# A change to a kernel

A Trainium2 kernel in raw Bass. Each change is traced through the code before it is run; then its result is given, and at the end why.

## The inputs

From the reference program:

~~~python
kernel_name = 'mk_xattn_seq_d1_seqx_r2_d3dc25'
_drawn_inputs = setup_inputs
def setup_inputs(seed: int=0):
    np.random.seed(seed)
    _w = jnp.asarray
    def _rec_inputs():
        import jax
        import jax.numpy as jnp
        _rk = jax.random.key(seed)
        x = -0.0003929 + 0.9999 * jax.random.normal(jax.random.fold_in(_rk, 1), (8, 512, 1024), jnp.float32)
        _lenS = 512 - jax.random.randint(jax.random.fold_in(_rk, 7), (8,), 0, max(1, 512 // 4) + 1, jnp.int32)
        _lenS2 = 512 - jax.random.randint(jax.random.fold_in(_rk, 8), (8,), 0, max(1, 512 // 4) + 1, jnp.int32)
        _ctx_2048P = jax.random.normal(jax.random.fold_in(_rk, 11), (8, 16, 1024), jnp.float32)
        _ctx_2048c = jax.random.dirichlet(jax.random.fold_in(_rk, 511), 0.3 * jnp.ones((16,), jnp.float32), (8, 512))
        _ctx_2048t = jnp.einsum('bsk,bkd->bsd', _ctx_2048c, _ctx_2048P)
        _ctx_2048t = _ctx_2048t * jax.lax.rsqrt(jnp.mean(jnp.square(_ctx_2048t)) + 1e-12) * 0.953939
        ctx_2048 = 2.81802e-05 + 1.00001 * (_ctx_2048t + 0.3 * jax.random.normal(jax.random.fold_in(_rk, 611), (8, 512, 1024), jnp.float32))
        return (x, ctx_2048)
    x, ctx_2048 = _rec_inputs()
    def _L0_xattn_setup():
        import jax, jax.numpy as jnp
        import numpy as np
        B, C1, C2, N = (8, 512, 512, 1024)
        D = C2 // 8
        key = jax.random.key(seed)
        ks = jax.random.split(key, 8)
        s1 = 1.0 / np.sqrt(C1)
        s2 = 1.0 / np.sqrt(C2)
        return {'x1': jax.random.normal(ks[0], (B, C1, N), jnp.float32), 'x2': jax.random.normal(ks[1], (B, C2, N), jnp.float32), 'Wq': jax.random.uniform(ks[2], (D, C1), jnp.float32, -s1, s1), 'bq': jax.random.uniform(ks[3], (D,), jnp.float32, -s1, s1), 'Wk': jax.random.uniform(ks[4], (D, C2), jnp.float32, -s2, s2), 'bk': jax.random.uniform(ks[5], (D,), jnp.float32, -s2, s2), 'Wv': jax.random.uniform(ks[6], (C1, C2), jnp.float32, -s2, s2), 'bv': jax.random.uniform(ks[7], (C1,), jnp.float32, -s2, s2)}
    _L0_xattn_all = _L0_xattn_setup()
    _L0_xattn_in = {k: v for k, v in _L0_xattn_all.items() if k in ('Wq', 'bq', 'Wk', 'bk', 'Wv', 'bv')}
    del _L0_xattn_all
    return {'x': x, 'ctx_2048': ctx_2048, 'L0_xattn_Wq': _L0_xattn_in['Wq'], 'L0_xattn_bq': _L0_xattn_in['bq'], 'L0_xattn_Wk': _L0_xattn_in['Wk'], 'L0_xattn_bk': _L0_xattn_in['bk'], 'L0_xattn_Wv': _L0_xattn_in['Wv'], 'L0_xattn_bv': _L0_xattn_in['bv']}
def setup_inputs(seed=0):
    import zlib
    import numpy as np
    out = dict(_drawn_inputs(seed))
    spreads = {}
    factors = {'L0_xattn_bq': 2.746, 'L0_xattn_bk': 8.0}
    for name, (base, spread) in spreads.items():
        noise = np.random.default_rng([zlib.crc32(name.encode()), seed]).standard_normal(out[name].shape)
        drawn = base * np.exp(spread * noise) if base else spread * noise
        out[name] = jnp.asarray(drawn.astype(out[name].dtype))
    for name, factor in factors.items():
        out[name] = (out[name] * factor).astype(out[name].dtype)
    return out
~~~

## The kernel

This version passes the check below.

~~~python
from contextlib import ExitStack
import concourse.bass as bass
from concourse import mybir
F32 = mybir.dt.float32
F32R = mybir.dt.float32r
ACT = mybir.ActivationFunctionType
ALU = mybir.AluOpType
AX_X = mybir.AxisListType.X
B, C, N, D = 8, 512, 1024, 64
P = 128
KT = C // P
CT = C // P
MT = N // P
HALVES = 2
NH = N // HALVES
NT = NH // P
ST = HALVES * NT
OG = HALVES * CT
ACC = MT + OG
BANKS = 4
OUTS = 4
Q = 32
NQ = P // Q
PAIRS = MT // 2
DVE_PAIRS = PAIRS // 2 + PAIRS
MOVED = NQ * NQ * 16
def build(nc, x1_d, x2_d, wq_d, bq_d, wk_d, bk_d, wv_d, bv_d, out_d):
    with ExitStack() as ctx:
        def sb(name, shape, dt):
            return ctx.enter_context(nc.sbuf_tensor(name, shape, dt))
        def psum(name, shape):
            return ctx.enter_context(nc.psum_tensor(name, shape, F32))
        def sem(name):
            return ctx.enter_context(nc.semaphore(name))
        stage = sb("stage", [P, KT, N], F32)
        xs_hi = sb("xs_hi", [P, KT, N], F32R)
        xs_lo = sb("xs_lo", [P, KT, N], F32R)
        vt_hi = sb("vt_hi", [P, MT, C], F32R)
        vt_lo = sb("vt_lo", [P, MT, C], F32R)
        probs = sb("probs", [P, 2, N], F32)
        blocks = sb("blocks", [P, N // Q, NT, Q], F32)
        pt_raw = sb("pt_raw", [P, MT, NH], F32)
        pt_hi = sb("pt_hi", [P, MT, NH], F32R)
        pt_lo = sb("pt_lo", [P, MT, NH], F32R)
        q_st = sb("q_st", [P, N], F32R)
        k_hh = sb("k_hh", [P, N], F32R)
        k_ll = sb("k_ll", [P, N], F32R)
        cross = sb("cross", [D, N], F32)
        full = sb("full", [D, N], F32)
        o_sb = sb("o_sb", [P, OUTS, NH], F32)
        wv_hi = sb("wv_hi", [P, KT, C], F32R)
        wv_lo = sb("wv_lo", [P, KT, C], F32R)
        wq_s = sb("wq_s", [P, KT, P], F32R)
        wk_s = sb("wk_s", [P, KT, P], F32R)
        ident = sb("ident", [P, P], F32)
        bias_q = sb("bias_q", [D, 1], F32)
        bias_k = sb("bias_k", [D, 1], F32)
        bias_v = sb("bias_v", [P, CT], F32)
        negmax = sb("negmax", [P, ST], F32)
        rowsum = sb("rowsum", [P, ST], F32)
        inv = sb("inv", [P, ST], F32)
        wv_raw = pt_raw[:, 0:KT, :]
        wq_raw = pt_raw[:, KT, 0:KT * D].rearrange("p (k d) -> p k d", d=D)
        wk_raw = pt_raw[:, KT, KT * D:2 * KT * D].rearrange("p (k d) -> p k d", d=D)
        x0_raw = blocks[:].rearrange("p (k a) t r -> p k (a t r)", k=KT)
        x0_hi = pt_hi[:].rearrange("p (k a) n -> p k (a n)", k=KT)
        x0_lo = pt_lo[:].rearrange("p (k a) n -> p k (a n)", k=KT)
        acc_ps = psum("acc_ps", [P, BANKS, NH])
        s_ps = psum("s_ps", [P, 2, 2, NH])
        s_wk = sem("s_wk")
        s_wq = sem("s_wq")
        s_bk = sem("s_bk")
        s_bqv = sem("s_bqv")
        s_wv = [sem(f"s_wv_{k}") for k in range(KT)]
        s_x0 = [sem(f"s_x0_{k}") for k in range(KT)]
        s_in = [sem(f"s_in_{k}") for k in range(KT)]
        s_res = [sem(f"s_res_{i}") for i in range(OUTS)]
        s_out = [sem(f"s_out_{i}") for i in range(OUTS)]
        s_moved = sem("s_moved")
        s_zero = sem("s_zero")
        s_ident = sem("s_ident")
        s_wkhi = sem("s_wkhi")
        s_wklo = sem("s_wklo")
        s_wqhi = sem("s_wqhi")
        s_wqlo = sem("s_wqlo")
        s_wvhi = sem("s_wvhi")
        s_wvlo = sem("s_wvlo")
        s_x1hi = sem("s_x1hi")
        s_x1lo_e = sem("s_x1lo_e")
        s_x1lo_o = sem("s_x1lo_o")
        s_x2hi = sem("s_x2hi")
        s_x2lo = sem("s_x2lo")
        s_x2lo_last = sem("s_x2lo_last")
        s_q = sem("s_q")
        s_k = sem("s_k")
        s_qcross = sem("s_qcross")
        s_kcross = sem("s_kcross")
        s_qsum = sem("s_qsum")
        s_ksum = sem("s_ksum")
        s_qhi = sem("s_qhi")
        s_qlo = sem("s_qlo")
        s_khi = sem("s_khi")
        s_klo = sem("s_klo")
        s_s = sem("s_s")
        s_max = sem("s_max")
        s_exp = sem("s_exp")
        s_inv = sem("s_inv")
        s_norm = sem("s_norm")
        s_blk = sem("s_blk")
        s_phi = sem("s_phi")
        s_plo = sem("s_plo")
        s_plo_odd = sem("s_plo_odd")
        s_used = sem("s_used")
        s_v = sem("s_v")
        s_vhi = sem("s_vhi")
        s_o = sem("s_o")
        s_acc = sem("s_acc")
        block = ctx.enter_context(nc.Block())
        def turned(t):
            return s_ps[:, t % 2, :, :].rearrange("p a (m r) -> p (a m) r", r=Q)
        def pt_tile(pt, t):
            return pt.rearrange("p m (i t r) -> p t (m i) r", i=NQ, t=NT)[:, t, :, :]
        def half_of(b, h):
            return b * HALVES + h
        @block.sync
        def _(sp):
            def load(src, b, k):
                sp.dma_start(stage[:, k, :], src[b, k * P:(k + 1) * P, :]).then_inc(s_in[k], 16)
            def residual(b, h, c):
                sp.dma_start(o_sb[:, c, :],
                             x1_d[b, c * P:(c + 1) * P, h * NH:(h + 1) * NH]).then_inc(s_res[c], 16)
            def next_residual(b, h, c):
                sp.wait_ge(s_out[c], half_of(b, h) * 16)
                residual(b, h, c)
            def store(b, h, c):
                sp.wait_ge(s_acc, b * ACC + BANKS + MT + h * CT + c + 1)
                sp.dma_start(out_d[b, c * P:(c + 1) * P, h * NH:(h + 1) * NH],
                             o_sb[:, c, :]).then_inc(s_out[c], 16)
            def move(b, h, quadrants=range(NQ)):
                if 0 in quadrants:
                    sp.wait_ge(s_blk, half_of(b, h) * NT + NT)
                for i in quadrants:
                    src = blocks[i * Q:(i + 1) * Q, :, :, :].rearrange("p (m j) t r -> p j m (t r)", j=NQ)
                    for j in range(NQ):
                        sp.dma_start(pt_raw[j * Q:(j + 1) * Q, :, i * P:(i + 1) * P],
                                     src[:, j, :, :]).then_inc(s_moved, 16)
            def next_x2(b, k):
                sp.wait_ge((s_x1lo_e, s_x1lo_o)[k % 2], b * 2 + k // 2 + 1)
                load(x2_d, b, k)
            def batch(b, last):
                nb = b + 1
                if not last:
                    for k in range(KT - 1):
                        sp.wait_ge(s_x2lo, b * (KT - 1) + k + 1)
                        load(x1_d, nb, k)
                    sp.wait_ge(s_x2lo_last, b + 1)
                    load(x1_d, nb, KT - 1)
                move(b, 1, range(0, 2))
                if not last:
                    next_x2(nb, 0)
                move(b, 1, range(2, NQ))
                if not last:
                    for k in range(1, KT):
                        next_x2(nb, k)
                store(b, 0, 0)
                store(b, 0, 1)
                next_residual(b, 1, 0)
                for c in (2, 3):
                    store(b, 0, c)
                    next_residual(b, 1, c - 1)
                store(b, 1, 0)
                next_residual(b, 1, 3)
                for c in range(1, CT):
                    store(b, 1, c)
                    if not last:
                        next_residual(nb, 0, c - 1)
                if not last:
                    move(nb, 0)
                    next_residual(nb, 0, CT - 1)
            for k in range(KT):
                load(x2_d, 0, k)
                if k == 0:
                    sp.dma_start(wk_raw, wk_d.rearrange("(k p) d -> p k d", p=P)).then_inc(s_wk, 16)
            for k in range(KT):
                sp.dma_start(wv_raw[:, k, :], wv_d[k * P:(k + 1) * P, :]).then_inc(s_wv[k], 16)
            sp.dma_start(wq_raw, wq_d.rearrange("(k p) d -> p k d", p=P)).then_inc(s_wq, 16)
            for k in range(KT):
                sp.dma_start(x0_raw[:, k, :], x1_d[0, k * P:(k + 1) * P, :]).then_inc(s_x0[k], 16)
                if k == 0:
                    sp.dma_start(bias_k[:], bk_d.rearrange("(d a) -> d a", a=1)).then_inc(s_bk, 16)
            sp.dma_start(bias_q[:], bq_d.rearrange("(d a) -> d a", a=1)).then_inc(s_bqv, 16)
            sp.dma_start(bias_v[:], bv_d.rearrange("(p c) -> p c", p=P)).then_inc(s_bqv, 16)
            for c in range(CT):
                residual(0, 0, c)
            with sp.Fori(0, B - 1) as b:
                batch(b, False)
            batch(B - 1, True)
            for i in range(OUTS):
                sp.wait_ge(s_out[i], 16 * B * HALVES)
        @block.gpsimd
        def _(pool):
            def low(out, src, hi):
                return nc.gpsimd.tensor_tensor(out, src, hi.bitcast(F32), ALU.subtract)
            nc.gpsimd.memset(ident[:], 0.0).then_inc(s_zero, 1)
            pool.wait_ge(s_zero, 1)
            nc.gpsimd.affine_select(out=ident[:], in_=ident[:], compare_op=ALU.not_equal, fill=1.0, base=0,
                                    pattern=[[-1, P]], channel_multiplier=1).then_inc(s_ident, 1)
            pool.wait_ge(s_wqhi, 1)
            low(wq_s[:, :, D:2 * D], wq_raw, wq_s[:, :, 0:D]).then_inc(s_wqlo, 1)
            for k in (0, 2):
                pool.wait_ge(s_x1hi, k + 1)
                low(x0_lo[:, k, :], x0_raw[:, k, :], x0_hi[:, k, :]).then_inc(s_x1lo_e, 1)
            def p_lo(b, j):
                pool.wait_ge(s_phi, half_of(b, 0) * PAIRS + j + 1)
                low(pt_lo[:, 2 * j:2 * j + 2, :], pt_raw[:, 2 * j:2 * j + 2, :],
                    pt_hi[:, 2 * j:2 * j + 2, :]).then_inc(s_plo_odd, 1)
            with pool.Fori(0, B - 1) as b:
                for k in (0, 2):
                    pool.wait_ge(s_x1hi, b * KT + KT + k + 1)
                    low(xs_lo[:, k, :], stage[:, k, :], xs_hi[:, k, :]).then_inc(s_x1lo_e, 1)
                for k in range(KT - 1):
                    pool.wait_ge(s_x2hi, b * KT + KT + k + 1)
                    low(xs_lo[:, k, :], stage[:, k, :], xs_hi[:, k, :]).then_inc(s_x2lo, 1)
                p_lo(b + 1, 1)
                p_lo(b + 1, 3)
        @block.scalar
        def _(act):
            def copy(out, in_):
                return nc.scalar.activation(out, in_, ACT.Copy)
            def round_x1(b, k):
                act.wait_ge(s_in[k], b * 32)
                copy(xs_hi[:, k, :], stage[:, k, :]).then_inc(s_x1hi, 1)
            def round_x2(b, k):
                act.wait_ge(s_in[k], b * 32 + 16)
                copy(xs_hi[:, k, :], stage[:, k, :]).then_inc(s_x2hi, 1)
            def cross_rows(slot):
                return copy(cross[:], s_ps[D:2 * D, slot, :, :].rearrange("p a n -> p (a n)"))
            def q_cross(b):
                act.wait_ge(s_q, b + 1)
                cross_rows(0).then_inc(s_qcross, 1)
            def q_high(b):
                act.wait_ge(s_qsum, b + 1)
                copy(q_st[0:D, :], full[:]).then_inc(s_qhi, 1)
            def k_cross(b):
                act.wait_ge(s_k, b + 1)
                cross_rows(1).then_inc(s_kcross, 1)
            def k_high(b):
                act.wait_ge(s_ksum, b + 1)
                for half in range(2):
                    copy(k_hh[half * D:(half + 1) * D, :], full[:]).then_inc(s_khi, 1)
            def exp(b, t, first=False):
                act.wait_ge(s_max, b * ST + t + 1)
                if not first:
                    act.wait_ge(s_blk, b * ST + t - 1)
                nc.scalar.activation(probs[:, t % 2, :], s_ps[:, t % 2, :, :].rearrange("p a n -> p (a n)"),
                                     ACT.Exp, bias=negmax[:, t:t + 1],
                                     accum_out=rowsum[:, t:t + 1]).then_inc(s_exp, 1)
            def v_hi(b, m):
                act.wait_ge(s_v, b * MT + m + 1)
                copy(vt_hi[:, m, :], acc_ps[:, m % BANKS, :]).then_inc(s_vhi, 1)
            def p_hi(b, h, j):
                if j == 0:
                    act.wait_ge(s_moved, half_of(b, h) * MOVED)
                if j < PAIRS - 1:
                    act.wait_ge(s_used, half_of(b, h) * (PAIRS - 1) - (PAIRS - 1) + j + 1)
                else:
                    act.wait_ge(s_o, half_of(b, h) * CT)
                copy(pt_hi[:, 2 * j:2 * j + 2, :], pt_raw[:, 2 * j:2 * j + 2, :]).then_inc(s_phi, 1)
            def v_phase(b):
                v_hi(b, 1)
                exp(b, 4)
                v_hi(b, 2)
                exp(b, 5)
                v_hi(b, 3)
                p_hi(b, 0, 0)
                p_hi(b, 0, 1)
                v_hi(b, 4)
                p_hi(b, 0, 2)
                p_hi(b, 0, 3)
                v_hi(b, 5)
                exp(b, 6)
                v_hi(b, 6)
                v_hi(b, 7)
            def batch(b, last):
                nb = b + 1
                if not last:
                    round_x1(nb, 0)
                    round_x1(nb, 1)
                exp(b, 7)
                if not last:
                    round_x1(nb, 2)
                    round_x1(nb, 3)
                    q_cross(nb)
                    round_x2(nb, 0)
                    q_high(nb)
                p_hi(b, 1, 0)
                if not last:
                    round_x2(nb, 1)
                p_hi(b, 1, 1)
                if not last:
                    round_x2(nb, 2)
                p_hi(b, 1, 2)
                p_hi(b, 1, 3)
                if not last:
                    round_x2(nb, 3)
                if last:
                    return
                k_cross(nb)
                k_high(nb)
                for t in range(NT):
                    exp(nb, t)
                v_hi(nb, 0)
                v_phase(nb)
            def first_p_hi(t):
                act.wait_ge(s_blk, t + 1)
                copy(pt_tile(pt_hi, t), turned(t)).then_inc(s_phi, 1)
            for k in range(KT):
                act.wait_ge(s_in[k], 16)
                copy(xs_hi[:, k, :], stage[:, k, :]).then_inc(s_x2hi, 1)
                if k == 0:
                    act.wait_ge(s_wk, 16)
                    copy(wk_s[:, :, 0:D], wk_raw).then_inc(s_wkhi, 1)
            for k in range(KT):
                act.wait_ge(s_wv[k], 16)
                copy(wv_hi[:, k, :], wv_raw[:, k, :]).then_inc(s_wvhi, 1)
            k_cross(0)
            act.wait_ge(s_wq, 16)
            copy(wq_s[:, :, 0:D], wq_raw).then_inc(s_wqhi, 1)
            for k in range(KT):
                if k == KT - 1:
                    v_hi(0, 0)
                act.wait_ge(s_x0[k], 16)
                copy(x0_hi[:, k, :], x0_raw[:, k, :]).then_inc(s_x1hi, 1)
            v_hi(0, 1)
            k_high(0)
            q_cross(0)
            v_hi(0, 2)
            q_high(0)
            v_hi(0, 3)
            exp(0, 0, first=True)
            exp(0, 1, first=True)
            v_hi(0, 4)
            first_p_hi(0)
            first_p_hi(1)
            v_hi(0, 5)
            exp(0, 2)
            exp(0, 3)
            v_hi(0, 6)
            first_p_hi(2)
            first_p_hi(3)
            exp(0, 4)
            v_hi(0, 7)
            exp(0, 5)
            exp(0, 6)
            with act.Fori(0, B - 1) as b:
                batch(b, False)
            batch(B - 1, True)
        @block.vector
        def _(dve):
            def sub(out, a, hi):
                return nc.vector.tensor_tensor(out, a, hi.bitcast(F32), ALU.subtract)
            def join(bias, slot):
                return nc.vector.scalar_tensor_tensor(
                    out=full[:], in0=s_ps[0:D, slot, :, :].rearrange("p a n -> p (a n)"), scalar=bias[:, 0:1],
                    in1=cross[:], op0=ALU.add, op1=ALU.add)
            def q_sum(b):
                dve.wait_ge(s_qcross, b + 1)
                join(bias_q, 0).then_inc(s_qsum, 1)
            def q_low(b):
                dve.wait_ge(s_qhi, b + 1)
                sub(q_st[D:2 * D, :], full[:], q_st[0:D, :]).then_inc(s_qlo, 1)
            def k_sum(b):
                dve.wait_ge(s_kcross, b + 1)
                join(bias_k, 1).then_inc(s_ksum, 1)
            def k_low(b):
                for half in range(2):
                    dve.wait_ge(s_khi, b * 2 + half + 1)
                    sub(k_ll[half * D:(half + 1) * D, :], full[:], k_hh[0:D, :]).then_inc(s_klo, 1)
            def low_x1(b, k):
                dve.wait_ge(s_x1hi, b * KT + k + 1)
                sub(xs_lo[:, k, :], stage[:, k, :], xs_hi[:, k, :]).then_inc(s_x1lo_o, 1)
            def low_x2(b, k):
                dve.wait_ge(s_x2hi, b * KT + k + 1)
                return sub(xs_lo[:, k, :], stage[:, k, :], xs_hi[:, k, :])
            def neg_max(b, t):
                dve.wait_ge(s_s, b * ST + t + 1)
                nc.vector.tensor_reduce(negmax[:, t:t + 1], s_ps[:, t % 2, :, :].rearrange("p a n -> p (a n)"),
                                        AX_X, ALU.max, negate=True).then_inc(s_max, 1)
            def normalise(b, t):
                dve.wait_ge(s_exp, b * ST + t + 1)
                nc.vector.reciprocal(inv[:, t:t + 1], rowsum[:, t:t + 1]).then_inc(s_inv, 1)
                dve.wait_ge(s_inv, b * ST + t + 1)
                nc.vector.tensor_scalar(probs[:, t % 2, :], probs[:, t % 2, :], inv[:, t:t + 1], None,
                                        ALU.mult).then_inc(s_norm, 1)
            def turn(b, t, first=False):
                h, i = t // NT, t % NT
                if i == 0 and not first:
                    dve.wait_ge(s_moved, half_of(b, h) * MOVED - MOVED)
                dve.wait_ge(s_norm, b * ST + t + 1)
                nc.vector.transpose(blocks[:, :, i, :],
                                    probs[:, t % 2, :].rearrange("p (j r) -> p j r", r=Q)).then_inc(s_blk, 1)
            def v_lo(b, m):
                dve.wait_ge(s_vhi, b * MT + m + 1)
                sub(vt_lo[:, m, :], acc_ps[:, m % BANKS, :], vt_hi[:, m, :]).then_inc(s_acc, 1)
            def p_lo(b, h, j):
                dve.wait_ge(s_phi, half_of(b, h) * PAIRS + j + 1)
                sub(pt_lo[:, 2 * j:2 * j + 2, :], pt_raw[:, 2 * j:2 * j + 2, :],
                    pt_hi[:, 2 * j:2 * j + 2, :]).then_inc(s_plo, 1)
            def out(b, h, c):
                dve.wait_ge(s_o, b * OG + h * CT + c + 1)
                dve.wait_ge(s_res[c], half_of(b, h) * 16 + 16)
                nc.vector.scalar_tensor_tensor(
                    out=o_sb[:, c, :], in0=acc_ps[:, c % BANKS, :], scalar=bias_v[:, c:c + 1],
                    in1=o_sb[:, c, :], op0=ALU.add, op1=ALU.add).then_inc(s_acc, 1)
            def v_phase(b):
                v_lo(b, 1)
                neg_max(b, 4)
                v_lo(b, 2)
                normalise(b, 4)
                neg_max(b, 5)
                v_lo(b, 3)
                normalise(b, 5)
                turn(b, 4)
                p_lo(b, 0, 0)
                v_lo(b, 4)
                neg_max(b, 6)
                p_lo(b, 0, 2)
                turn(b, 5)
                v_lo(b, 5)
                normalise(b, 6)
                v_lo(b, 6)
                neg_max(b, 7)
                turn(b, 6)
                v_lo(b, 7)
                normalise(b, 7)
            def batch(b, last):
                nb = b + 1
                dve.wait_ge(s_plo_odd, b * 2 + 2)
                turn(b, 7)
                if not last:
                    low_x1(nb, 1)
                    low_x1(nb, 3)
                out(b, 0, 0)
                out(b, 0, 1)
                if not last:
                    dve.wait_ge(s_klo, nb * 2)
                    q_sum(nb)
                    q_low(nb)
                out(b, 0, 2)
                for j in range(PAIRS - 1):
                    p_lo(b, 1, j)
                p_lo(b, 1, PAIRS - 1)
                if not last:
                    low_x2(nb, KT - 1).then_inc(s_x2lo_last, 1)
                out(b, 0, 3)
                out(b, 1, 0)
                if not last:
                    dve.wait_ge(s_qlo, nb + 1)
                    k_sum(nb)
                    k_low(nb)
                out(b, 1, 1)
                if last:
                    out(b, 1, 2)
                    out(b, 1, 3)
                    return
                neg_max(nb, 0)
                normalise(nb, 0)
                neg_max(nb, 1)
                turn(nb, 0)
                out(b, 1, 2)
                normalise(nb, 1)
                neg_max(nb, 2)
                turn(nb, 1)
                normalise(nb, 2)
                neg_max(nb, 3)
                turn(nb, 2)
                out(b, 1, 3)
                normalise(nb, 3)
                turn(nb, 3)
                v_lo(nb, 0)
                v_phase(nb)
            def first_p_lo(t):
                dve.wait_ge(s_phi, t + 1)
                sub(pt_tile(pt_lo, t), turned(t), pt_tile(pt_hi, t)).then_inc((s_plo, s_plo_odd)[t % 2], 1)
            nc.vector.memset(negmax[:], 0.0).then_inc(s_acc, BANKS)
            for k in range(KT):
                low_x2(0, k).then_inc(s_x2lo if k < KT - 1 else s_x2lo_last, 1)
                if k == 0:
                    dve.wait_ge(s_wkhi, 1)
                    sub(wk_s[:, :, D:2 * D], wk_raw, wk_s[:, :, 0:D]).then_inc(s_wklo, 1)
            for k in range(KT):
                dve.wait_ge(s_wvhi, k + 1)
                sub(wv_lo[:, k, :], wv_raw[:, k, :], wv_hi[:, k, :]).then_inc(s_wvlo, 1)
            dve.wait_ge(s_bk, 16)
            k_sum(0)
            for k in (1, 3):
                dve.wait_ge(s_x1hi, k + 1)
                sub(x0_lo[:, k, :], x0_raw[:, k, :], x0_hi[:, k, :]).then_inc(s_x1lo_o, 1)
                v_lo(0, k // 2)
            k_low(0)
            dve.wait_ge(s_bqv, 2 * 16)
            dve.wait_ge(s_klo, 2)
            q_sum(0)
            v_lo(0, 2)
            q_low(0)
            v_lo(0, 3)
            neg_max(0, 0)
            neg_max(0, 1)
            normalise(0, 0)
            normalise(0, 1)
            v_lo(0, 4)
            first_p_lo(0)
            first_p_lo(1)
            v_lo(0, 5)
            neg_max(0, 2)
            neg_max(0, 3)
            normalise(0, 2)
            normalise(0, 3)
            v_lo(0, 6)
            first_p_lo(2)
            first_p_lo(3)
            neg_max(0, 4)
            neg_max(0, 5)
            normalise(0, 4)
            v_lo(0, 7)
            dve.wait_ge(s_x1lo_e, 2)
            turn(0, 4, first=True)
            normalise(0, 5)
            neg_max(0, 6)
            turn(0, 5)
            neg_max(0, 7)
            normalise(0, 6)
            turn(0, 6)
            normalise(0, 7)
            with dve.Fori(0, B - 1) as b:
                batch(b, False)
            batch(B - 1, True)
        @block.tensor
        def _(pe):
            def project_tile(weights, hi, lo, slot, k, by_rows=False):
                for part, x in enumerate((hi, lo)):
                    for h in range(HALVES):
                        cols = x[:, k, h * NH:(h + 1) * NH]
                        if by_rows:
                            cols = cols.rearrange("p (i t r) -> p t i r", i=NQ, t=NT)
                        mm = nc.tensor.matmul(s_ps[:, slot, h, :], weights[:, k, :], cols,
                                              start=(k == 0 and part == 0), stop=(k == KT - 1 and part == 1))
                return mm
            def scores(t):
                rows = q_st[:, t * P:(t + 1) * P]
                for h in range(HALVES):
                    cols = slice(h * NH, (h + 1) * NH)
                    nc.tensor.matmul(s_ps[:, t % 2, h, :], rows, k_hh[:, cols], start=True, stop=False)
                    mm = nc.tensor.matmul(s_ps[:, t % 2, h, :], rows, k_ll[:, cols], start=False, stop=True)
                mm.then_inc(s_s, 1)
            def scores_first(b, t):
                if t == 0:
                    pe.wait_ge(s_qsum, b + 1)
                    pe.wait_ge(s_qlo, b + 1)
                    pe.wait_ge(s_klo, b * 2 + 2)
                else:
                    pe.wait_ge(s_ksum, b + 1)
                scores(t)
            def scores_next(b, t):
                pe.wait_ge(s_exp, b * ST + t - 1)
                scores(t)
            def v_tile(m, k):
                cols = slice(m * P, (m + 1) * P)
                for x, w in ((xs_hi, wv_hi), (xs_hi, wv_lo), (xs_lo, wv_hi)):
                    mm = nc.tensor.matmul(acc_ps[:, m % BANKS, :], x[:, k, cols], w[:, k, :],
                                          start=(k == 0 and w is wv_hi and x is xs_hi),
                                          stop=(k == KT - 1 and x is xs_lo))
                return mm
            def v_group(b, m, part=None):
                if part != 1:
                    pe.wait_ge(s_acc, b * ACC + m + 1)
                for k in range(KT // 2 if part == 1 else 0, KT // 2 if part == 0 else KT):
                    mm = v_tile(m, k)
                if part != 0:
                    mm.then_inc(s_v, 1)
            def out_part(b, h, c, m):
                if m == 0:
                    pe.wait_ge(s_acc, b * ACC + MT + h * CT + c + 1)
                if c == 0:
                    if h == 0:
                        pe.wait_ge(s_acc, b * ACC + BANKS + m + 1)
                    if m % 2 == 0:
                        j = m // 2
                        if h == 1:
                            pe.wait_ge(s_plo, b * DVE_PAIRS + PAIRS // 2 + j + 1)
                        elif j % 2 == 0:
                            pe.wait_ge(s_plo, b * DVE_PAIRS + j // 2 + 1)
                        else:
                            pe.wait_ge(s_plo_odd, b * 2 + j // 2 + 1)
                cols = slice(c * P, (c + 1) * P)
                for v, p in ((vt_hi, pt_hi), (vt_hi, pt_lo), (vt_lo, pt_hi)):
                    mm = nc.tensor.matmul(acc_ps[:, c % BANKS, :], v[:, m, cols], p[:, m, :],
                                          start=(m == 0 and v is vt_hi and p is pt_hi),
                                          stop=(m == MT - 1 and v is vt_lo))
                if m == MT - 1:
                    mm.then_inc(s_o, 1)
                elif c == CT - 1 and m % 2:
                    mm.then_inc(s_used, 1)
            def q_next(b):
                pe.wait_ge(s_exp, b * ST - 1)
                for k in range(KT):
                    pe.wait_ge((s_x1lo_e, s_x1lo_o)[k % 2], b * 2 + k // 2 + 1)
                    mm = project_tile(wq_s, xs_hi, xs_lo, 0, k, by_rows=True)
                mm.then_inc(s_q, 1)
            def k_next(b):
                pe.wait_ge(s_exp, b * ST)
                for k in range(KT):
                    if k < KT - 1:
                        pe.wait_ge(s_x2lo, b * (KT - 1) + k + 1)
                    else:
                        pe.wait_ge(s_x2lo_last, b + 1)
                    mm = project_tile(wk_s, xs_hi, xs_lo, 1, k)
                mm.then_inc(s_k, 1)
            def v_phase(b):
                for m in range(1, MT):
                    v_group(b, m)
                    if m in (1, 2, 4, 5):
                        scores_next(b, NT + (1, 2, 4, 5).index(m))
            def batch(b, last):
                nb = b + 1
                for c in range(CT):
                    for m in range(MT):
                        if (c, m) == (2, 0) and not last:
                            q_next(nb)
                        out_part(b, 0, c, m)
                for c in range(CT):
                    for m in range(MT):
                        if not last:
                            if (c, m) == (1, 0):
                                k_next(nb)
                            if (c, m) == (2, 3):
                                scores_first(nb, 0)
                            if (c, m) == (2, 6):
                                scores_first(nb, 1)
                            if (c, m) == (3, 1):
                                scores_next(nb, 2)
                            if (c, m) == (3, 5):
                                scores_next(nb, 3)
                        out_part(b, 1, c, m)
                if last:
                    return
                v_group(nb, 0)
                v_phase(nb)
            def first_turn(t):
                pe.wait_ge(s_norm, t + 1)
                for m in range(MT):
                    mm = nc.tensor.transpose(s_ps[:, t % 2, m // NT, (m % NT) * P:(m % NT + 1) * P],
                                             probs[:, t % 2, m * P:(m + 1) * P], ident[:])
                mm.then_inc(s_blk, 1)
            def first_scores(t):
                pe.wait_ge((s_plo, s_plo_odd)[t % 2], t // 2)
                scores(t)
            pe.wait_ge(s_wklo, 1)
            for k in range(KT):
                if k < KT - 1:
                    pe.wait_ge(s_x2lo, k + 1)
                else:
                    pe.wait_ge(s_x2lo_last, 1)
                mk = project_tile(wk_s, xs_hi, xs_lo, 1, k)
            mk.then_inc(s_k, 1)
            pe.wait_ge(s_acc, 1)
            for k in range(KT):
                pe.wait_ge(s_wvlo, k + 1)
                mv = v_tile(0, k)
            mv.then_inc(s_v, 1)
            v_group(0, 1)
            pe.wait_ge(s_wqlo, 1)
            for k in range(KT):
                if k == 2:
                    v_group(0, 2, part=0)
                pe.wait_ge((s_x1lo_e, s_x1lo_o)[k % 2], k // 2 + 1)
                mq = project_tile(wq_s, x0_hi, x0_lo, 0, k, by_rows=True)
            mq.then_inc(s_q, 1)
            v_group(0, 2, part=1)
            v_group(0, 3)
            v_group(0, 4, part=0)
            scores_first(0, 0)
            scores_first(0, 1)
            v_group(0, 4, part=1)
            v_group(0, 5, part=0)
            pe.wait_ge(s_ident, 1)
            first_turn(0)
            first_turn(1)
            v_group(0, 5, part=1)
            first_scores(2)
            first_scores(3)
            v_group(0, 6)
            first_turn(2)
            first_turn(3)
            v_group(0, 7, part=0)
            first_scores(4)
            first_scores(5)
            v_group(0, 7, part=1)
            scores_next(0, 6)
            scores_next(0, 7)
            with pe.Fori(0, B - 1) as b:
                batch(b, False)
            batch(B - 1, True)
_INS = ["x", "ctx_2048", "L0_xattn_Wq", "L0_xattn_bq", "L0_xattn_Wk", "L0_xattn_bk", "L0_xattn_Wv", "L0_xattn_bv"]
def kernel(**inputs):
    import numpy as _np
    import concourse.bacc as _bacc
    from concourse import mybir as _mybir
    from concourse.bass_utils import run_bass_kernel_spmd as _run
    nc = _bacc.Bacc("TRN2", target_bir_lowering=False, num_devices=1)
    arrays, args = {}, []
    for name in _INS:
        a = _np.asarray(inputs[name])
        if a.ndim == 2:
            a = a.T
        if name == "L0_xattn_bv":
            a = a.reshape(CT, P).T.reshape(C)
        a = _np.ascontiguousarray(a)
        arrays[f"in_{name}_dram"] = a
        args.append(nc.dram_tensor(f"in_{name}_dram", a.shape, _mybir.dt.from_np(a.dtype), kind="ExternalInput").ap())
    out = nc.dram_tensor("out_dram", (B, C, N), F32, kind="ExternalOutput").ap()
    build(nc, *args, out)
    r = _run(nc, [arrays], core_ids=[0])
    return r.results[0]["out_dram"]
~~~

## The check

Each version is built for the chip and then run in the instruction-level simulator with its race detector on. The run must end, and the outputs must be finite and agree with the reference within bounds. A version can fail by a data race, a semaphore race, a deadlock, NaN or inf, wrong values, a read of memory that it has not written, or a refusal by the build. The simulator fills memory that was never written with NaN and refuses most reads of bytes that still belong to an earlier tile.

## Change 1, to the kernel above

~~~diff
--- before.py
+++ after.py
@@ -44,7 +44,8 @@
         pt_lo = sb("pt_lo", [P, MT, NH], F32R)
         q_st = sb("q_st", [P, N], F32R)
         k_hh = sb("k_hh", [P, N], F32R)
-        k_ll = sb("k_ll", [P, N], F32R)
+        q_dup = sb("q_dup", [P, N], F32R)
+        k_lo = sb("k_lo", [P, NH], F32R)
         cross = sb("cross", [D, N], F32)
         full = sb("full", [D, N], F32)
         o_sb = sb("o_sb", [P, OUTS, NH], F32)
@@ -241,6 +242,7 @@
             def q_high(b):
                 act.wait_ge(s_qsum, b + 1)
                 copy(q_st[0:D, :], full[:]).then_inc(s_qhi, 1)
+                copy(q_dup[D:2 * D, :], full[:]).then_inc(s_qhi, 1)
             def k_cross(b):
                 act.wait_ge(s_k, b + 1)
                 cross_rows(1).then_inc(s_kcross, 1)
@@ -367,15 +369,16 @@
                 dve.wait_ge(s_qcross, b + 1)
                 join(bias_q, 0).then_inc(s_qsum, 1)
             def q_low(b):
-                dve.wait_ge(s_qhi, b + 1)
+                dve.wait_ge(s_qhi, b * 2 + 1)
                 sub(q_st[D:2 * D, :], full[:], q_st[0:D, :]).then_inc(s_qlo, 1)
             def k_sum(b):
                 dve.wait_ge(s_kcross, b + 1)
                 join(bias_k, 1).then_inc(s_ksum, 1)
             def k_low(b):
-                for half in range(2):
-                    dve.wait_ge(s_khi, b * 2 + half + 1)
-                    sub(k_ll[half * D:(half + 1) * D, :], full[:], k_hh[0:D, :]).then_inc(s_klo, 1)
+                for h in range(HALVES):
+                    dve.wait_ge(s_khi, b * 2 + h + 1)
+                    cols = slice(h * NH, (h + 1) * NH)
+                    sub(k_lo[h * D:(h + 1) * D, :], full[:, cols], k_hh[0:D, cols]).then_inc(s_klo, 1)
             def low_x1(b, k):
                 dve.wait_ge(s_x1hi, b * KT + k + 1)
                 sub(xs_lo[:, k, :], stage[:, k, :], xs_hi[:, k, :]).then_inc(s_x1lo_o, 1)
@@ -456,6 +459,7 @@
                 out(b, 1, 0)
                 if not last:
                     dve.wait_ge(s_qlo, nb + 1)
+                    dve.wait_ge(s_qhi, nb * 2 + 2)
                     k_sum(nb)
                     k_low(nb)
                 out(b, 1, 1)
@@ -547,16 +551,19 @@
                                               start=(k == 0 and part == 0), stop=(k == KT - 1 and part == 1))
                 return mm
             def scores(t):
-                rows = q_st[:, t * P:(t + 1) * P]
+                rows = slice(t * P, (t + 1) * P)
                 for h in range(HALVES):
-                    cols = slice(h * NH, (h + 1) * NH)
-                    nc.tensor.matmul(s_ps[:, t % 2, h, :], rows, k_hh[:, cols], start=True, stop=False)
-                    mm = nc.tensor.matmul(s_ps[:, t % 2, h, :], rows, k_ll[:, cols], start=False, stop=True)
+                    nc.tensor.matmul(s_ps[:, t % 2, h, :], q_st[:, rows], k_hh[:, h * NH:(h + 1) * NH],
+                                     start=True, stop=False)
+                for h, q_hi in enumerate((q_st[0:D, rows], q_dup[D:2 * D, rows])):
+                    mm = nc.tensor.matmul(s_ps[:, t % 2, h, :], q_hi, k_lo[h * D:(h + 1) * D, :],
+                                          start=False, stop=True)
                 mm.then_inc(s_s, 1)
             def scores_first(b, t):
                 if t == 0:
                     pe.wait_ge(s_qsum, b + 1)
                     pe.wait_ge(s_qlo, b + 1)
+                    pe.wait_ge(s_qhi, b * 2 + 2)
                     pe.wait_ge(s_klo, b * 2 + 2)
                 else:
                     pe.wait_ge(s_ksum, b + 1)
~~~

### Trace

1. The diff, in order.
 - Allocations: `k_ll` [P, N] goes; `q_dup` [P, N] and `k_lo` [P, NH] come, all F32R.
 - `q_high`: a second ACT copy, `full` to `q_dup[D:2*D]`, so `s_qhi` rises by 2 a batch.
 - `q_low`: its wait becomes `b * 2 + 1`.
 - `k_low`: one column half per trip into `k_lo[h*D:(h+1)*D]`, still two increments of `s_klo`.
 - DVE `batch`: an added `s_qhi` wait before `k_sum(nb)`.
 - `scores`: two K=128 matmuls, then two K=64 matmuls on partitions 0-63 and 64-127, in the two `s_ps` banks of slot t % 2.
 - `scores_first`: an added `s_qhi` wait at t == 0.

2. Space. The nine 16384-byte arrays (stage, xs_hi, xs_lo, vt_hi, vt_lo, blocks, pt_raw, pt_hi, pt_lo) make 147456. Adding probs 8192 gives 155648. Then q_st, k_hh, q_dup, cross and full at 4096 each and k_lo 2048 give 178176. o_sb 8192, wv_hi and wv_lo 16384, wq_s and wk_s 4096, ident 512 give 207360. The biases and statistics add 120 bytes, 207480 in all. The Trainium skill's SBUF page gives about 208 KiB usable, so about 5,300 bytes remain. PSUM is unchanged at 4 + 4 banks.

3. Arithmetic. `q_st` holds q_hi over q_lo; `k_hh` holds k_hi twice. The first pair gives (q_hi + q_lo)·k_hi. For h=0 the second matmul is `q_st[0:D, rows]` with `k_lo[0:D, :]`, and `k_low` trip 0 put columns 0-511 there. For h=1 it is `q_dup[D:2*D, rows]` with `k_lo[D:2*D, :]`, and trip 1 put columns 512-1023 there. Both give q_hi·k_lo for the right bank. What is dropped is q_lo·k_lo, the product of two rounding residues, of the kind already dropped in the V and output products (hi·hi, hi·lo, lo·hi). The larger `bk` factor of 8 does not change that the term is second order relative to q·k. The values remain close.

4. Operand legality. `k_low` trip 1 reads `full[:, 512:1024]` and `k_hh[0:D, 512:1024]`, both starting at partition 0, and writes from partition 64. Two SBUF inputs in one quadrant do not form the hang pair. ACT copying from partitions 0-63 to 64-127 is the kind of move `k_hh` second half already needs, and the output is written as F32R. In the matmuls, stationary and moving start together at 0 or at 64, which are tile row positions the Trainium skill's TensorE page lists; K is 64 and N is 512, one bank. `q_dup[0:D]` is never written, but nothing reads it.

5. PSUM accumulation. Can the h=1 start clear h=0's bits? For t=0: `start=True` into slot 0, bank h=0, then `start=True` into slot 0, bank h=1. A zero region is one bank, so h=0's written bits stay. The two `start=False` matmuls then add, each in its own bank, over the same 128 partitions and 512 columns. For t=7, slot 1, the same.

6. Row tiles. The two K=64 matmuls use different row groups and may overlap in time; different row tiles may not write one bank at once. Here they write banks h=0 and h=1. The K=128 matmul into bank h=1 uses all rows, so it shares rows with both small tiles, and matmuls start and complete in program order. The next `scores` or `first_turn` begins on full rows. `mm.then_inc(s_s, 1)` sits on the h=1 matmul only; does it cover bank h=0? The TensorE page finds completion in pc order even for concurrent tiles, so one increment on the last is sound.

7. Counts of `s_qhi`. Batch 0: first copy 1, second copy 2. `q_low(0)` waits for 1, exactly the copy that made `q_st[0:D]`. `scores_first(0, 0)` waits for 2. Batch 1: 3 and 4, against waits 3 and 4. Batch 7: 15 and 16, against 15 and 16. Only ACT increments, in FIFO order, so value 2b+1 cannot come from another source. `s_klo` still ends batch b at 2b+2, matching the waits in `scores_first` and `wait_ge(s_klo, nb * 2)`.

8. Overwrite of `full` while the new copy reads it. `k_sum(nb)` follows `wait_ge(s_qhi, nb * 2 + 2)`, so both copies have finished. In the prologue `k_sum(0)` precedes `q_sum(0)`, so the next overwrite after `q_high(0)` is `q_sum(1)`. Its `s_klo >= 2` is already met and alone says nothing about `q_dup`. However PE waited `s_qhi >= 2` before `scores(0)`, which raises `s_s`, and DVE waited for that in `neg_max(0, 0)` long before `q_sum(1)`. For later batches `full` then holds k; `k_low` waited `s_khi` for both ACT copies, and `q_sum` waits for both `s_klo`. Ordered.

9. Overwrite of `q_dup` and `k_lo`. `q_high(nb)` follows `s_qsum`, `s_qcross` and `s_q`, raised by `q_next(nb)`, which PE issues after `scores_next(b, 7)`; PE completes matmuls in order, so the row-64 read of `q_dup` is over. `k_low(nb)` follows `s_khi`, `s_kcross` and `s_k` from `k_next(nb)`, which itself waits `s_exp` at 8(b+1), after `scores(7)` was consumed. First reads: every later `scores(t)` sits behind `scores_first(b, 0)` on PE, so all four pieces exist.

10. Deadlock. The new copy sits right after the first on ACT and needs no further wait. DVE's new wait at batch nb therefore needs only `q_sum(nb)`, earlier on DVE itself. PE's new wait comes at (2, 3) of the second half, after `q_next`, and `scores_first` already depended on the later `s_klo`. No cycle forms.

11. Leftover names: `k_ll` appeared only in `k_low` and `scores`, both rewritten; the loop registers only enter linear expressions.

12. Weighing. No fault was met. The riskiest new access is the ACT read of `full` for `q_dup`, closed by the `nb * 2 + 2` wait and, for batch 0, by `s_qhi` through `s_s`. The remaining doubt is whether the builder takes F32R on 64-row tiles at partition 64; the Trainium skill names no objection. The forecast is a pass.

Verdict before the run: it passes the check (chance of passing: 86 in 100).

### Result

The version passed the check. It also gave the right result on a Trainium2 chip.

## Why change 1 passed

A near version failed with a data race:

~~~text
RaceCondition: Single-core race (core 0)
READ(k_hh) without proper synchronization with prior op WRITE(k_hh) which is Activation instruction #58, but this READ is only synchronized with Activation instructions through #57.
Prior Instruction I-510 : ACT Activation out=[dt.float32r@k_hh_set+65536:[[1024, 64], [1, 1024]]] in=[dt.float32@full_set:[[1024, 64], [1, 1024]], 0, 1, 0] func=ActivationFunctionType.Copy  update:S[s_khi]++1
[cut]
~~~

From that version to this one:

~~~diff
--- before.py
+++ after.py
@@ -376,6 +376,6 @@
                 join(bias_k, 1).then_inc(s_ksum, 1)
             def k_low(b):
-                dve.wait_ge(s_khi, b * 2 + 1)
                 for h in range(HALVES):
+                    dve.wait_ge(s_khi, b * 2 + h + 1)
                     cols = slice(h * NH, (h + 1) * NH)
                     sub(k_lo[h * D:(h + 1) * D, :], full[:, cols], k_hh[0:D, cols]).then_inc(s_klo, 1)
@@ -460,4 +460,5 @@
                 if not last:
                     dve.wait_ge(s_qlo, nb + 1)
+                    dve.wait_ge(s_qhi, nb * 2 + 2)
                     k_sum(nb)
                     k_low(nb)
~~~

The easiest place to break is the upper half of `k_hh`. ACT writes `k_hh` in two copies in `k_high`, each raising `s_khi` by 1. `k_low` reads only `k_hh[0:D, cols]`, so its own data needs only the first copy. PE's `scores` reads all 128 partitions of `k_hh` but never waits on `s_khi`. In the loop, the `s_qsum`, `s_qlo`, `s_qhi` and `s_ksum` values that PE waits for do not depend on `k_high(nb)`, so only `s_klo >= b * 2 + 2` can cover it. DVE must therefore pass on the second copy's completion.

The printed version does so with `dve.wait_ge(s_khi, b * 2 + h + 1)`: trip h=1 waits for 2b+2 before raising `s_klo` to 2b+2. The near version waited once for `b * 2 + 1`, so full `s_klo` proved only the first copy. The other added line, the wait on `s_qhi`, protects `full`; it cannot cover `k_hh`, because ACT issues `q_high(nb)` before `k_high(nb)`.

Its message fits. The unsynchronized write is the `k_hh` copy at offset 65536, which is 64 rows of 1024 elements, the upper half, and the read is covered one ACT instruction short, through #57 of #58. The message's reader is cut, but in the code only the K=128 matmuls of `scores` read that half, since DVE reads `k_hh[0:D]` alone.

The rule comes from the code and the message: of a third engine's work, a semaphore passed on by another engine carries only what that engine's own waits had proved.

The trace in hindsight. Steps 7 to 10 carried the forecast with counts that recompute. The trace did not close the riskiest read: step 9's "so all four pieces exist" leaves out why PE may read `k_hh[D:2*D]`, and step 8 uses the two `s_khi` waits only to protect `full`. The chain from `s_khi` 2b+2 through trip h=1 to `s_klo` 2b+2 is what the near run tests. The result settles step 12's doubt: the builder accepts F32R operands at partition 64, and the result on the chip was right.

To carry over. When a producer loop is recut so its reads no longer need every write of a buffer, check whether another engine relied on that loop's waits for the unread part; here, in the loop, PE learned of both `k_hh` copies only through `s_klo`.
